# Layer-norm apply split between VectorE and ScalarE, with attention-tail, gather and start-up reordering

A Trainium2 kernel in raw Bass, reviewed for correctness before it was run.

## The reference

~~~python
import numpy as np
import jax
import jax.numpy as jnp
def _softmax(x, axis=-1):
    return jax.nn.softmax(x, axis=axis)
def _gelu(x):
    return jax.nn.gelu(x, approximate=True)
def _silu(x):
    return jax.nn.silu(x)
def _sigmoid(x):
    return jax.nn.sigmoid(x)
def _layernorm(x, axis=-1, eps=1e-05):
    m = jnp.mean(x, axis=axis, keepdims=True)
    v = jnp.var(x, axis=axis, keepdims=True)
    return (x - m) / jnp.sqrt(v + eps)
def _scatter_add(tgt, idx, src, axis=0):
    return tgt.at[idx].add(src)
def _segment_sum(src, seg, n):
    return jax.ops.segment_sum(src, seg, n)
kernel_name = 'mk_prb_d1_jaxref_r8_58298f'
def setup_inputs(seed: int=0):
    np.random.seed(seed)
    _w = jnp.asarray
    def _L0_attn_setup():
        import jax, jax.numpy as jnp
        import numpy as np
        N_HEAD = 16
        key = jax.random.key(seed)
        k1, k2, k3, k4, k5 = jax.random.split(key, 5)
        B, T, C = (8, 256, 128)
        hs = C // N_HEAD
        return {'ids': jax.random.normal(k1, (B, T, C), dtype=jnp.float32), 'qkv_w': jax.random.normal(k2, (3 * hs, C), dtype=jnp.float32) * C ** (-0.5), 'qkv_b': jax.random.normal(k3, (3 * hs,), dtype=jnp.float32) * 0.02, 'proj_w': jax.random.normal(k4, (C, C), dtype=jnp.float32) * C ** (-0.5), 'proj_b': jax.random.normal(k5, (C,), dtype=jnp.float32) * 0.02}
    _L0_attn_in = _L0_attn_setup()
    def _L0_ffn_setup():
        import jax, jax.numpy as jnp
        import numpy as np
        B, T, D, FF, E, TOP_K = (4, 256, 128, 512, 8, 2)
        key = jax.random.key(seed)
        k0, k1, k2, k3 = jax.random.split(key, 4)
        x = jax.random.normal(k0, (B, T, D), dtype=jnp.float32)
        router_w = jax.random.normal(k1, (E, D), dtype=jnp.float32) * D ** (-0.5)
        w1 = jax.random.normal(k2, (E, D, FF), dtype=jnp.float32) * D ** (-0.5)
        w2 = jax.random.normal(k3, (E, FF, D), dtype=jnp.float32) * FF ** (-0.5)
        return {'x': x, 'router_w': router_w, 'w1': w1, 'w2': w2}
    _L0_ffn_in = _L0_ffn_setup()
    _d = {'L0_attn_ids': _L0_attn_in['ids'], 'L0_attn_qkv_w': _L0_attn_in['qkv_w'], 'L0_attn_qkv_b': _L0_attn_in['qkv_b'], 'L0_attn_proj_w': _L0_attn_in['proj_w'], 'L0_attn_proj_b': _L0_attn_in['proj_b'], 'L0_ffn_router_w': _L0_ffn_in['router_w'], 'L0_ffn_w1': _L0_ffn_in['w1'], 'L0_ffn_w2': _L0_ffn_in['w2']}
    _x0 = _d['L0_attn_ids']
    _d['L0_attn_ids'] = jax.random.normal(jax.random.fold_in(jax.random.key(seed), 1), (16, 256, 128), dtype=_x0.dtype)
    del _x0
    return _d
def reference(L0_attn_ids, L0_attn_qkv_w, L0_attn_qkv_b, L0_attn_proj_w, L0_attn_proj_b, L0_ffn_router_w, L0_ffn_w1, L0_ffn_w2):
    def _L0_attn_ref(ids, qkv_w, qkv_b, proj_w, proj_b):
        import jax, jax.numpy as jnp
        import numpy as np
        N_HEAD = 16
        B, T, C = ids.shape
        hs = qkv_w.shape[0] // 3
        qkv = ids @ qkv_w.T + qkv_b
        q, k, v = jnp.split(qkv, 3, axis=-1)
        wei = jnp.einsum('btd,bsd->bts', q, k)
        tril = jnp.tril(jnp.ones((T, T), dtype=bool))
        wei = jnp.where(tril, wei, jnp.float32(0.0))
        out_h = jnp.einsum('bts,bsd->btd', wei, v)
        out = jnp.tile(out_h, (1, 1, N_HEAD))
        return out @ proj_w.T + proj_b
    def _L0_ffn_ref(x, router_w, w1, w2):
        import jax, jax.numpy as jnp
        import numpy as np
        B, T, D, FF, E, TOP_K = (4, 256, 128, 512, 8, 2)
        b, t, d = x.shape
        e, k = (router_w.shape[0], TOP_K)
        xf = x.reshape(-1, d)
        n = xf.shape[0]
        logits = xf @ router_w.T
        topv, topi = jax.lax.top_k(logits, k)
        topw = jax.nn.softmax(topv.astype(jnp.float32), axis=-1).astype(x.dtype)
        idx_flat = topi.reshape(-1)
        w_flat = topw.reshape(-1)
        sort_idx = jnp.argsort(idx_flat)
        src = jnp.repeat(jnp.arange(n), k)
        rev = src[sort_idx]
        sw = w_flat[sort_idx]
        perm = xf[rev]
        chunks = perm.reshape(e, n * k // e, d)
        h = jax.nn.gelu(jnp.einsum('ecd,edf->ecf', chunks, w1), approximate=False)
        y = jnp.einsum('ecf,efd->ecd', h, w2).reshape(n * k, d)
        y = y * sw[:, None]
        out = jnp.zeros((n, d), dtype=x.dtype).at[rev].add(y)
        return out.reshape(b, t, d)
    x = L0_attn_ids
    xn = _layernorm(x, axis=-1)
    x = x + _L0_attn_ref(xn, L0_attn_qkv_w, L0_attn_qkv_b, L0_attn_proj_w, L0_attn_proj_b) + _L0_ffn_ref(xn, L0_ffn_router_w, L0_ffn_w1, L0_ffn_w2)
    return x
_drawn_inputs = setup_inputs
def setup_inputs(seed=0):
    import zlib
    import numpy as np
    out = dict(_drawn_inputs(seed))
    spreads = {}
    factors = {'L0_attn_proj_b': 198.065,
     'L0_ffn_router_w': 8.0,
     'L0_ffn_w1': 7.826,
     'L0_ffn_w2': 7.146,
     'L0_attn_qkv_b': 2.726}
    for name, (base, spread) in spreads.items():
        noise = np.random.default_rng([zlib.crc32(name.encode()), seed]).standard_normal(out[name].shape)
        drawn = base * np.exp(spread * noise) if base else spread * noise
        out[name] = jnp.asarray(drawn.astype(out[name].dtype))
    for name, factor in factors.items():
        out[name] = (out[name] * factor).astype(out[name].dtype)
    return out
~~~

## The kernel before

This version passed the check below.

~~~python
from contextlib import ExitStack
import concourse.bass as bass
from concourse import mybir
ALU = mybir.AluOpType
ACT = mybir.ActivationFunctionType
AX = mybir.AxisListType
F32 = mybir.dt.float32
BF16 = mybir.dt.bfloat16
I32 = mybir.dt.int32
U32 = mybir.dt.uint32
P = 128
EPS = 1e-5
FILL = -3.0e38
class Steps:
    def __init__(self, engine, semaphore):
        self.engine, self.semaphore, self.count, self.base = engine, semaphore, 0, 0
    def end(self, instruction):
        instruction.then_inc(self.semaphore, 1)
        self.count += 1
    def settle(self):
        self.engine.wait_ge(self.semaphore, self.base + self.count)
def layer_program(nc, ids, qkv_w, qkv_b, proj_w, proj_b, router_w, w1, w2, out):
    B, T, D = ids.shape
    HS = qkv_w.shape[0] // 3
    NH = D // HS
    KROW, VROW, RROW = 32, 64, 72
    ROWS = RROW + router_w.shape[0]
    E, _, FF = w1.shape
    N = B * T
    NT = N // P
    TG = 4
    NG = NT // TG
    ITEMS = 2 * NT
    CT = ITEMS // E
    HALF = 512
    HT = HALF // P
    PLACES = 2 * N // P
    EARLY = 2 * CT
    RAMP = 16
    FC = FF // P
    BT = T // P
    PAIRS = B // 2
    assert D == P and T == 2 * P and NG == E and PAIRS == NG and B == 2 * E and CT * P == 2 * HALF and HS == 8 and E == 8
    x_rows = ids.rearrange("b t d -> (b t) d").rearrange("(i p) d -> p i d", p=P)
    out_rows = out.rearrange("b t d -> (b t) d").rearrange("(i p) d -> p i d", p=P)
    xn_dram = nc.dram_tensor("xn_scratch", [N, D], F32).ap()
    xn_rows = xn_dram.rearrange("(i p) d -> p i d", p=P)
    y_dram = nc.dram_tensor("y_scratch", [2 * N, D], F32).ap()
    y_rows = y_dram.rearrange("(k i p) d -> p k i d", k=2, p=P)
    w1_rows = w1.rearrange("e d f -> d e f")
    w2_rows = w2.rearrange("e (c p) d -> p e c d", p=P)
    with ExitStack() as ctx:
        def sb(name, shape, dt=F32):
            return ctx.enter_context(nc.sbuf_tensor(name, shape, dt))
        def sem(name):
            return ctx.enter_context(nc.semaphore(name))
        bank = [ctx.enter_context(nc.psum_tensor(f"bank{n}", [P, 512], F32)) for n in range(8)]
        turn_ps, mid_ps, y_ps, back_ps = bank[0:2], bank[2:4], bank[4:6], bank[6:8]
        x_all = sb("x_all", [P, NT, D])
        base = sb("base", [P, NT, D])
        qkv_t = sb("qkv_t", [P, N])
        logits = sb("logits", [P, NT, E])
        stats = sb("stats", [P, 2, TG, 6])
        mv = sb("mv", [P, 2, TG, 2])
        eps = sb("eps", [P, TG])
        var_eps = sb("var_eps", [P, 2, TG])
        power = sb("power", [P, TG])
        rstd = sb("rstd", [P, 2, TG])
        xn = sb("xn", [P, 2, TG, D])
        xn_t = sb("xn_t", [P, 2, TG * P])
        w_in = sb("w_in", [P, D])
        w_in_t = sb("w_in_t", [P, P])
        in_bias = sb("in_bias", [P, 1])
        proj_in = sb("proj_in", [P, D])
        proj_sum = sb("proj_sum", [P, HS])
        proj_t = sb("proj_t", [P, D])
        out_bias = sb("out_bias", [P, D])
        ident = sb("ident", [P, P])
        not_before = sb("not_before", [P, P], BF16)
        ones = sb("ones", [P, P], BF16)
        lane = sb("lane", [P, 1])
        item_tile = sb("item_tile", [P, ITEMS], BF16)
        prefer = sb("prefer", [P, E])
        best = sb("best", [P, 2, NT])
        hit = sb("hit", [P, 2, NT, E])
        hit_rank = sb("hit_rank", [P, NT])
        choice = sb("choice", [P, 2, NT, E])
        rest = sb("rest", [P, NT, E])
        chosen = sb("chosen", [P, E * NT], BF16)
        through = sb("through", [P, E * NT])
        place = sb("place", [P, E * NT])
        zeros = sb("zeros", [P, E * NT])
        pos = sb("pos", [P, ITEMS])
        pos_i = sb("pos_i", [P, ITEMS], I32)
        lo_i = sb("lo_i", [P, ITEMS], I32)
        hi_i = sb("hi_i", [P, ITEMS], I32)
        lo = sb("lo", [P, ITEMS], BF16)
        hi = sb("hi", [P, ITEMS], BF16)
        late = sb("late", [P, 2 * NT * D])
        y_in = late[:].rearrange("p (k i d) -> p k i d", k=2, i=NT)
        ramp = late[:, 0:P * ITEMS // 2].bitcast(BF16).rearrange("p (h j) -> p h j", j=ITEMS)
        lo_hot = late[:, P * ITEMS // 2:P * ITEMS].bitcast(BF16).rearrange("p (h j) -> p h j", j=ITEMS)
        hi_hot = sb("hi_hot", [P, PLACES, ITEMS], BF16)
        hi_val = sb("hi_val", [P, 2, PLACES, ITEMS], BF16)
        part = sb("part", [P, 2, PLACES])
        item = sb("item", [P, PLACES])
        second = sb("second", [P, PLACES])
        item_u = sb("item_u", [P, PLACES], U32)
        token_u = sb("token_u", [P, PLACES], U32)
        gap = sb("gap", [P, NT])
        weight = sb("weight", [P, 2, NT])
        wsum = sb("wsum", [P, NT])
        w1_s = [sb(f"w1_s{s}", [P, FF]) for s in range(2)]
        w2_s = [sb(f"w2_s{s}", [P, FC, D]) for s in range(2)]
        token_s = [sb(f"token_s{s}", [P, CT], U32) for s in range(2)]
        item_s = [sb(f"item_s{s}", [P, CT], U32) for s in range(2)]
        rows_s = [sb(f"rows_s{s}", [P, CT, D]) for s in range(2)]
        rows_t = sb("rows_t", [P, 2, HALF])
        mid = sb("mid", [P, FC, HALF])
        y_t = sb("y_t", [P, 2, HALF])
        y_s = [sb(f"y_s{s}", [P, CT, D]) for s in range(2)]
        k_s = [sb(f"k_s{s}", [P, 2 * T]) for s in range(2)]
        v_s = [sb(f"v_s{s}", [P, 2 * T]) for s in range(2)]
        vp_s = [sb(f"vp_s{s}", [P, 2 * BT, D]) for s in range(2)]
        wei_s = [[sb(f"wei_s{s}{a}", [P, 3 * P]) for a in range(2)] for s in range(2)]
        x_in = [sem(f"x_in{g}") for g in range(NG)]
        x_ready = sem("x_ready")
        w_in_zero = sem("w_in_zero")
        bias_zero = sem("bias_zero")
        w_in_in = sem("w_in_in")
        small_in = sem("small_in")
        proj_loaded = sem("proj_loaded")
        consts = sem("consts")
        pool_step = sem("pool_step")
        dve_step = sem("dve_step")
        held = sem("held")
        held_pe = sem("held_pe")
        mv_ready = sem("mv_ready")
        var_ready = sem("var_ready")
        rstd_ready = sem("rstd_ready")
        xn_ready = sem("xn_ready")
        xn_stored = [sem(f"xn_stored{s}") for s in range(2)]
        w_in_turned = sem("w_in_turned")
        w_in_ready = sem("w_in_ready")
        proj_summed = sem("proj_summed")
        proj_turned = sem("proj_turned")
        proj_ready = sem("proj_ready")
        xn_turned = sem("xn_turned")
        xn_t_ready = sem("xn_t_ready")
        logits_done = sem("logits_done")
        logits_ready = sem("logits_ready")
        qkv_done = sem("qkv_done")
        qkv_ready = sem("qkv_ready")
        kv_in = [sem(f"kv_in{s}") for s in range(2)]
        chosen_ready = sem("chosen_ready")
        counted = sem("counted")
        gap_ready = sem("gap_ready")
        gap_exp = sem("gap_exp")
        hot_ready = sem("hot_ready")
        listed = sem("listed")
        list_ready = sem("list_ready")
        w_loaded = [sem(f"w_loaded{s}") for s in range(2)]
        gathered = [[sem(f"gathered{s}{c}") for c in range(2)] for s in range(2)]
        scattered = [sem(f"scattered{s}") for s in range(2)]
        rows_turned = sem("rows_turned")
        rows_t_ready = sem("rows_t_ready")
        mid_done = sem("mid_done")
        mid_ready = sem("mid_ready")
        y_t_done = sem("y_t_done")
        y_t_ready = sem("y_t_ready")
        y_turned = sem("y_turned")
        y_ready = sem("y_ready")
        y_free = sem("y_free")
        ramp_start = sem("ramp_start")
        kv_zero = sem("kv_zero")
        proj_zero = sem("proj_zero")
        wei_done = sem("wei_done")
        wei_out = sem("wei_out")
        wei_ready = sem("wei_ready")
        vp_done = sem("vp_done")
        vp_ready = sem("vp_ready")
        att_done = sem("att_done")
        att_out = sem("att_out")
        x_added = sem("x_added")
        scaled = sem("scaled")
        weights_ready = sem("weights_ready")
        out_bias_in = sem("out_bias_in")
        combined = sem("combined")
        out_stored = sem("out_stored")
        block = ctx.enter_context(nc.Block())
        @block.sync
        def _(sp):
            for g in range(NG // 2):
                sp.dma_start(x_all[:, g * TG:(g + 1) * TG, :], x_rows[:, g * TG:(g + 1) * TG, :]).then_inc(x_in[g], 16)
            def keys_values(i, p):
                at = i * (2 * T)
                sp.dma_start(k_s[p][0:HS, :], qkv_t[KROW:KROW + HS, bass.ds(at, 2 * T)]).then_inc(kv_in[p], 16)
                sp.dma_start(v_s[p][0:HS, :], qkv_t[VROW:VROW + HS, bass.ds(at, 2 * T)]).then_inc(kv_in[p], 16)
            sp.wait_ge(kv_zero, 4)
            for s in range(2):
                sp.sem_inc(xn_stored[s], 16)
            AHEAD = 5
            for g in range(-AHEAD, NG):
                if g + AHEAD < NG:
                    sp.wait_ge(x_in[g + AHEAD], 16)
                    sp.sem_inc(x_ready, 1)
                if g >= 0:
                    sp.wait_ge(xn_ready, g + 1)
                    sp.dma_start(xn_rows[:, g * TG:(g + 1) * TG, :], xn[:, g % 2, :, :]).then_inc(xn_stored[g % 2], 16)
                if g in (3, 4):
                    sp.wait_ge(qkv_ready, g - 2)
                    keys_values(g - 3, g - 3)
            for s in range(2):
                sp.dma_start(w1_s[s][:], w1_rows[:, s, :]).then_inc(w_loaded[s], 16)
                sp.dma_start(w2_s[s][:], w2_rows[:, s, :, :]).then_inc(w_loaded[s], 16)
            sp.wait_ge(qkv_ready, NG)
            with sp.Fori(1, PAIRS // 2) as j:
                for p in range(2):
                    sp.wait_ge(vp_done, j * 2 + (p - 1))
                    keys_values(j * 2 + p, p)
            with sp.Fori(0, E // 2 - 1) as it:
                for s in range(2):
                    e = it * 2 + (2 + s)
                    sp.wait_ge(y_t_done, it * 4 + (2 + 2 * s))
                    sp.dma_start(w1_s[s][:], w1_rows[:, bass.ds(e, 1), :]).then_inc(w_loaded[s], 16)
                    sp.dma_start(w2_s[s][:], w2_rows[:, bass.ds(e, 1), :, :]).then_inc(w_loaded[s], 16)
            for s in range(2):
                sp.wait_ge(scattered[s], 16 * CT * E // 2)
            for g in range(NG):
                for k in range(2):
                    sp.dma_start(y_in[:, k, g * TG:(g + 1) * TG, :],
                                 y_rows[:, k, g * TG:(g + 1) * TG, :]).then_inc(x_in[g], 16)
            for g in range(NG):
                sp.wait_ge(combined, g + 1)
                sp.dma_start(out_rows[:, g * TG:(g + 1) * TG, :], base[:, g * TG:(g + 1) * TG, :]).then_inc(out_stored, 16)
            sp.wait_ge(out_stored, 16 * NG)
        @block.gpsimd
        def _(pool):
            step = Steps(pool, pool_step)
            nc.gpsimd.memset(w_in[:], 0.0).then_inc(w_in_zero, 1)
            nc.gpsimd.memset(in_bias[:], 0.0).then_inc(bias_zero, 1)
            nc.gpsimd.memset(power[:], -0.5)
            nc.gpsimd.memset(eps[:], EPS)
            step.end(nc.gpsimd.memset(ident[:], 0.0))
            step.settle()
            nc.gpsimd.affine_select(out=ident[:], in_=ident[:], compare_op=ALU.not_equal, fill=1.0, base=0,
                                    pattern=[[-1, P]], channel_multiplier=1).then_inc(consts, 1)
            nc.gpsimd.iota(ramp[:, 0:RAMP, :], [[1, RAMP], [0, ITEMS]], base=0, channel_multiplier=0,
                           allow_small_or_imprecise_dtypes=True).then_inc(ramp_start, 1)
            for s in range(2):
                nc.gpsimd.memset(k_s[s][:], 0.0).then_inc(kv_zero, 1)
                nc.gpsimd.memset(v_s[s][:], 0.0).then_inc(kv_zero, 1)
            nc.gpsimd.memset(proj_t[:], 0.0).then_inc(proj_zero, 1)
            with pool.Fori(0, NG // 2) as it:
                for s in range(2):
                    g = it * 2 + s
                    pool.wait_ge(mv_ready, g + 1)
                    nc.gpsimd.tensor_tensor(var_eps[:, s, :], mv[:, s, :, 1], eps[:], ALU.add).then_inc(var_ready, 1)
                    pool.wait_ge(var_ready, g + 1)
                    nc.gpsimd.tensor_tensor(rstd[:, s, :], var_eps[:, s, :], power[:], ALU.pow).then_inc(rstd_ready, 1)
            nc.gpsimd.memset(not_before[:], -1.0)
            nc.gpsimd.memset(ones[:], 1.0)
            nc.gpsimd.memset(zeros[:], 0.0)
            nc.gpsimd.iota(item_tile[:], [[1, ITEMS]], base=0, channel_multiplier=0, allow_small_or_imprecise_dtypes=True)
            nc.gpsimd.iota(lane[:], [[0, 1]], base=0, channel_multiplier=1, allow_small_or_imprecise_dtypes=True)
            step.end(nc.gpsimd.iota(prefer[:], [[-1, E]], base=E, channel_multiplier=0,
                                    allow_small_or_imprecise_dtypes=True))
            step.settle()
            nc.gpsimd.affine_select(out=not_before[:], in_=not_before[:], compare_op=ALU.is_ge, fill=0.0,
                                    base=0, pattern=[[-1, P]], channel_multiplier=1).then_inc(consts, 1)
            def mask(i, p):
                for a in range(2):
                    pool.wait_ge(wei_out, i * 2 + (a + 1))
                    pool.sem_inc(held, 1)
                    diagonal = wei_s[p][a][:].rearrange("p (b t) -> p b t", t=P)[:, 0:3:2, :]
                    nc.gpsimd.affine_select(out=diagonal, in_=diagonal, compare_op=ALU.is_ge, fill=0.0, base=0,
                                            pattern=[[0, 2], [1, P]], channel_multiplier=-1).then_inc(wei_ready, 1)
            with pool.Fori(0, PAIRS // 2 - 1) as j:
                for p in range(2):
                    mask(j * 2 + p, p)
            pool.sem_inc(y_free, 2)
            def take_tokens(e, s):
                step.end(nc.gpsimd.tensor_copy(token_s[s][:], token_u[:, bass.ds(e * CT, CT)]))
                step.settle()
                pool.sem_inc(held, 1)
            def gather(s, first=0, end=CT):
                for t in range(first, end):
                    nc.gpsimd.indirect_dma_start(
                        out=rows_s[s][:, t, :], out_offset=None, in_=xn_dram,
                        in_offset=bass.IndirectOffsetOnAxis(ap=token_s[s][:, t:t + 1], axis=0),
                    ).then_inc(gathered[s][t // HT], 16)
            def scatter(e, s):
                step.end(nc.gpsimd.tensor_copy(item_s[s][:], item_u[:, bass.ds(e * CT, CT)]))
                step.settle()
                for c in range(2):
                    pool.wait_ge(y_ready, e * 2 + (c + 3))
                    pool.sem_inc(held, 1)
                    for t in range(c * HT, (c + 1) * HT):
                        nc.gpsimd.indirect_dma_start(
                            out=y_dram, out_offset=bass.IndirectOffsetOnAxis(ap=item_s[s][:, t:t + 1], axis=0),
                            in_=y_s[s][:, t, :], in_offset=None,
                        ).then_inc(scattered[s], 16)
            pool.wait_ge(list_ready, 1)
            for s in range(2):
                pool.wait_ge(xn_stored[s], 16 * (NG // 2 + 1))
            take_tokens(0, 0)
            gather(0, 0, 3)
            mask(PAIRS - 2, 0)
            gather(0, 3, 7)
            mask(PAIRS - 1, 1)
            gather(0, 7, CT)
            take_tokens(1, 1)
            gather(1)
            pool.wait_ge(list_ready, 2)
            def exchange(e, s):
                pool.wait_ge(rows_turned, e * 2 + 2)
                take_tokens(e + 2, s)
                gather(s)
            def confirm(s, count):
                pool.wait_ge(scattered[s], count * (16 * CT))
                pool.sem_inc(y_free, 1)
            exchange(0, 0)
            scatter(0, 0)
            start = step.count
            with pool.Fori(0, (E - 4) // 2) as it:
                step.base = it * 4
                for s in (1, 0):
                    e = it * 2 + (2 - s)
                    exchange(e, s)
                    confirm(1 - s, it + 1)
                    scatter(e, s)
                assert step.count == start + 4
            step.base, step.count = 0, start + 4 * ((E - 4) // 2)
            exchange(E - 3, 1)
            confirm(0, E // 2 - 1)
            scatter(E - 3, 1)
            confirm(1, E // 2 - 1)
            scatter(E - 2, 0)
            scatter(E - 1, 1)
        @block.scalar
        def _(act):
            act.wait_ge(w_in_zero, 1)
            act.dma_start(w_in[0:HS, :], qkv_w[0:HS, :]).then_inc(w_in_in, 16)
            act.dma_start(w_in[KROW:KROW + HS, :], qkv_w[HS:2 * HS, :]).then_inc(w_in_in, 16)
            act.dma_start(w_in[VROW:VROW + HS, :], qkv_w[2 * HS:3 * HS, :]).then_inc(w_in_in, 16)
            act.dma_start(w_in[RROW:ROWS, :], router_w).then_inc(w_in_in, 16)
            for g in range(NG // 2, NG):
                act.dma_start(x_all[:, g * TG:(g + 1) * TG, :], x_rows[:, g * TG:(g + 1) * TG, :]).then_inc(x_in[g], 16)
            act.wait_ge(bias_zero, 1)
            act.dma_start(in_bias[0:HS, :], qkv_b[0:HS].unsqueeze(1)).then_inc(small_in, 16)
            act.dma_start(in_bias[KROW:KROW + HS, :], qkv_b[HS:2 * HS].unsqueeze(1)).then_inc(small_in, 16)
            act.dma_start(in_bias[VROW:VROW + HS, :], qkv_b[2 * HS:3 * HS].unsqueeze(1)).then_inc(small_in, 16)
            act.sem_inc(att_out, 2)
            def xn_t_out(g, s):
                act.wait_ge(xn_turned, g + 3)
                nc.scalar.copy(xn_t[:, s, :], turn_ps[s][:]).then_inc(xn_t_ready, 1)
            def features_out(g, s):
                act.wait_ge(logits_done, g + 1)
                nc.scalar.copy(logits[:, bass.ds(g * TG, TG), :],
                               y_ps[s][:, 0:TG * E].rearrange("p (t c) -> p t c", t=TG)).then_inc(logits_ready, 1)
                act.wait_ge(qkv_done, g + 1)
                nc.scalar.activation(qkv_t[:, bass.ds(g * (TG * P), TG * P)], mid_ps[s][:],
                                     ACT.Identity, bias=in_bias[:, 0:1]).then_inc(qkv_ready, 1)
            xn_t_out(0, 0)
            act.dma_start(proj_in[:], proj_w).then_inc(proj_loaded, 16)
            act.dma_start(out_bias[:], proj_b.unsqueeze(0).to_broadcast([P, D])).then_inc(out_bias_in, 16)
            act.wait_ge(small_in, 48)
            with act.Fori(0, NG // 2 - 1) as it:
                for s in range(2):
                    g = it * 2 + s
                    xn_t_out(g + 1, 1 - s)
                    features_out(g, s)
            xn_t_out(NG - 1, 1)
            features_out(NG - 2, 0)
            features_out(NG - 1, 1)
            act.wait_ge(proj_turned, 1)
            act.wait_ge(proj_zero, 1)
            nc.scalar.copy(proj_t[0:HS, :], back_ps[0][0:HS, 0:P]).then_inc(proj_ready, 1)
            def scores_out(i, p):
                for a in range(2):
                    act.wait_ge(wei_done, i * 2 + (a + 1))
                    nc.scalar.copy(wei_s[p][a][:], turn_ps[a][:, 0:3 * P]).then_inc(wei_out, 1)
            def values_out(i, p):
                act.wait_ge(vp_done, i + 1)
                nc.scalar.copy(vp_s[p][:].rearrange("p t d -> p (t d)"), mid_ps[p][:]).then_inc(vp_ready, 1)
            def attention_out(i, p):
                for a in range(2):
                    act.wait_ge(att_done, i * 2 + (a + 1))
                    nc.scalar.copy(base[:, bass.ds(i * (2 * BT) + a * BT, BT), :],
                                   y_ps[a][:, 0:BT * D].rearrange("p (t d) -> p t d", t=BT)).then_inc(att_out, 1)
            scores_out(0, 0)
            values_out(0, 0)
            with act.Fori(0, PAIRS // 2 - 1) as j:
                for p in range(2):
                    i = j * 2 + p
                    scores_out(i + 1, 1 - p)
                    values_out(i + 1, 1 - p)
                    attention_out(i, p)
            scores_out(PAIRS - 1, 1)
            values_out(PAIRS - 1, 1)
            attention_out(PAIRS - 2, 0)
            attention_out(PAIRS - 1, 1)
            act.wait_ge(gap_ready, 1)
            nc.scalar.activation(gap[:], gap[:], ACT.Exp).then_inc(gap_exp, 1)
            with act.Fori(0, E) as e:
                for c in range(2):
                    for f in range(FC):
                        act.wait_ge(mid_done, e * (2 * FC) + (c * FC + f + 1))
                        nc.scalar.activation(mid[:, f, :], mid_ps[f % 2][:], ACT.Gelu).then_inc(mid_ready, 1)
            act.wait_ge(weights_ready, 1)
            for g in range(NG):
                act.wait_ge(x_in[g], 48)
                for i in range(g * TG, (g + 1) * TG):
                    last = nc.scalar.activation(y_in[:, 0, i, :], y_in[:, 0, i, :], ACT.Copy, scale=weight[:, 0, i:i + 1])
                last.then_inc(scaled, 1)
        @block.vector
        def _(dve):
            step = Steps(dve, dve_step)
            def statistics(g, s):
                dve.wait_ge(x_ready, g + 1)
                for t in range(TG):
                    nc.vector.bn_stats(stats[:, s, t, :], x_all[:, bass.ds(g * TG + t, 1), :].squeeze(1))
                dve.drain()
                for t in range(TG):
                    last = nc.vector.bn_aggr(mv[:, s, t, :], stats[:, s, t, :])
                last.then_inc(mv_ready, 1)
            def normalise(g, s, it):
                dve.wait_ge(rstd_ready, g + 1)
                dve.wait_ge(xn_stored[s], it * 16 + 16)
                dve.wait_ge(xn_turned, g + 1)
                for t in range(TG):
                    last = nc.vector.tensor_scalar(xn[:, s, t, :], x_all[:, bass.ds(g * TG + t, 1), :].squeeze(1),
                                                   mv[:, s, t, 0:1], rstd[:, s, t:t + 1], ALU.subtract, ALU.mult)
                last.then_inc(xn_ready, 1)
            statistics(0, 0)
            dve.wait_ge(w_in_turned, 1)
            nc.vector.tensor_copy(w_in_t[:], mid_ps[0][:, 0:P]).then_inc(w_in_ready, 1)
            with dve.Fori(0, NG // 2 - 1) as it:
                for s in range(2):
                    g = it * 2 + s
                    statistics(g + 1, 1 - s)
                    normalise(g, s, it)
            dve.wait_ge(proj_loaded, 16)
            nc.vector.tensor_reduce(proj_sum[:], proj_in[:].rearrange("c (h d) -> c d h", h=NH), AX.X,
                                    ALU.add).then_inc(proj_summed, 1)
            statistics(NG - 1, 1)
            normalise(NG - 2, 0, NG // 2 - 1)
            normalise(NG - 1, 1, NG // 2 - 1)
            dve.wait_ge(ramp_start, 1)
            n = RAMP
            while n < P:
                step.end(nc.vector.tensor_scalar(ramp[:, n:2 * n, :], ramp[:, 0:n, :], float(n), None, ALU.add))
                step.settle()
                n *= 2
            dve.wait_ge(consts, 2)
            dve.wait_ge(logits_ready, NG)
            per_token = [P, NT, E]
            for k, left in enumerate((logits[:], rest[:])):
                step.end(nc.vector.tensor_reduce(best[:, k, :], left, AX.X, ALU.max))
                step.settle()
                step.end(nc.vector.tensor_tensor(hit[:, k, :, :], left,
                                                 best[:, k, :].unsqueeze(2).to_broadcast(per_token), ALU.is_equal))
                step.settle()
                step.end(nc.vector.tensor_tensor(hit[:, k, :, :], hit[:, k, :, :],
                                                 prefer[:].unsqueeze(1).to_broadcast(per_token), ALU.mult))
                step.settle()
                step.end(nc.vector.tensor_reduce(hit_rank[:], hit[:, k, :, :], AX.X, ALU.max))
                step.settle()
                step.end(nc.vector.tensor_tensor(choice[:, k, :, :], hit[:, k, :, :],
                                                 hit_rank[:].unsqueeze(2).to_broadcast(per_token), ALU.is_equal))
                step.settle()
                if k == 0:
                    step.end(nc.vector.scalar_tensor_tensor(rest[:], choice[:, 0, :, :], FILL, logits[:], ALU.mult,
                                                            ALU.add))
                    step.settle()
            nc.vector.tensor_tensor(chosen[:].rearrange("p (e i) -> p i e", e=E), choice[:, 0, :, :],
                                    choice[:, 1, :, :], ALU.add).then_inc(chosen_ready, 1)
            nc.vector.tensor_tensor(gap[:], best[:, 1, :], best[:, 0, :], ALU.subtract).then_inc(gap_ready, 1)
            dve.wait_ge(counted, 1)
            step.end(nc.vector.tensor_tensor_scan(through[:], back_ps[1][:, 0:NT * E], zeros[:], 0.0, ALU.add, ALU.add))
            step.settle()
            step.end(nc.vector.tensor_tensor(place[:], through[:], back_ps[0][:, 0:NT * E], ALU.add))
            step.settle()
            by_expert = place[:].rearrange("p (e i) -> p i e", e=E)
            for k in range(2):
                step.end(nc.vector.tensor_tensor(hit[:, k, :, :], choice[:, k, :, :], by_expert, ALU.mult))
            step.settle()
            step.end(nc.vector.tensor_reduce(pos[:], hit[:].rearrange("p k i e -> p (k i) e"), AX.X, ALU.add))
            step.settle()
            step.end(nc.vector.tensor_copy(pos_i[:], pos[:]))
            step.settle()
            nc.vector.tensor_scalar(lo_i[:], pos_i[:], P - 1, None, ALU.bitwise_and)
            step.end(nc.vector.tensor_scalar(hi_i[:], pos_i[:], 7, None, ALU.logical_shift_right))
            step.settle()
            nc.vector.tensor_copy(lo[:], lo_i[:])
            step.end(nc.vector.tensor_copy(hi[:], hi_i[:]))
            step.settle()
            def high_parts(a, b):
                n = b - a
                hot = hi_hot[:, a:b, :]
                step.end(nc.vector.tensor_tensor(hot, ramp[:, a:b, :], hi[:].unsqueeze(1).to_broadcast([P, n, ITEMS]),
                                                 ALU.is_equal))
                step.settle()
                nc.vector.tensor_scalar(hi_val[:, 0, a:b, :], hot, lane[:, 0:1], None, ALU.mult)
                return nc.vector.tensor_tensor(hi_val[:, 1, a:b, :], hot,
                                               item_tile[:].unsqueeze(1).to_broadcast([P, n, ITEMS]), ALU.mult)
            def list_out(a, b, ps):
                n = b - a
                step.end(nc.vector.tensor_copy(part[:, :, a:b], ps[:, 0:2 * n].rearrange("p (v h) -> p v h", v=2)))
                step.settle()
                step.end(nc.vector.scalar_tensor_tensor(item[:, a:b], part[:, 1, a:b], float(P), part[:, 0, a:b],
                                                        ALU.mult, ALU.add))
                step.settle()
                nc.vector.tensor_copy(item_u[:, a:b], item[:, a:b])
                step.end(nc.vector.tensor_scalar(second[:, a:b], item[:, a:b], float(N), -float(N), ALU.is_ge, ALU.mult))
                step.settle()
                nc.vector.tensor_tensor(token_u[:, a:b], item[:, a:b], second[:, a:b], ALU.add).then_inc(list_ready, 1)
            high_parts(0, EARLY)
            for k in range(2):
                items = slice(k * NT, (k + 1) * NT)
                nc.vector.tensor_tensor(lo_hot[:, :, items], ramp[:, :, items],
                                        lo[:, items].unsqueeze(1).to_broadcast([P, P, NT]), ALU.is_equal).then_inc(hot_ready, 1)
            dve.wait_ge(listed, 1)
            list_out(0, EARLY, back_ps[0])
            high_parts(EARLY, PLACES).then_inc(hot_ready, 1)
            dve.wait_ge(listed, 2)
            list_out(EARLY, PLACES, back_ps[1])
            dve.sem_inc(y_ready, 2)
            def rows_out(e, c):
                dve.wait_ge(rows_turned, e * 2 + (c + 1))
                nc.vector.tensor_copy(rows_t[:, c, :], turn_ps[c][:]).then_inc(rows_t_ready, 1)
            def expert(e, s, more):
                part_of_base = base[:, bass.ds(e * TG, TG), :]
                nc.vector.tensor_tensor(part_of_base, part_of_base, x_all[:, bass.ds(e * TG, TG), :],
                                        ALU.add).then_inc(x_added, 1)
                for c in range(2):
                    dve.wait_ge(y_t_done, e * 2 + (c + 1))
                    nc.vector.tensor_copy(y_t[:, c, :], y_ps[c][:]).then_inc(y_t_ready, 1)
                    if c == 1 and more:
                        rows_out(e + 1, 0)
                        rows_out(e + 1, 1)
                    if c == 1:
                        dve.wait_ge(x_added, e + 1)
                        nc.vector.tensor_tensor(part_of_base, part_of_base,
                                                out_bias[:].unsqueeze(1).to_broadcast([P, TG, D]), ALU.add)
                    dve.wait_ge(y_turned, e * 2 + (c + 1))
                    dve.wait_ge(y_free, e + 1)
                    nc.vector.tensor_copy(y_s[s][:, c * HT:(c + 1) * HT, :].rearrange("p t d -> p (t d)"),
                                          back_ps[c][:]).then_inc(y_ready, 1)
            rows_out(0, 0)
            rows_out(0, 1)
            dve.wait_ge(att_out, B + 2)
            dve.wait_ge(out_bias_in, 16)
            with dve.Fori(0, E // 2 - 1) as it:
                for s in range(2):
                    expert(it * 2 + s, s, True)
            expert(E - 2, 0, True)
            expert(E - 1, 1, False)
            dve.wait_ge(gap_exp, 1)
            step.end(nc.vector.tensor_scalar(wsum[:], gap[:], 1.0, None, ALU.add))
            step.settle()
            step.end(nc.vector.reciprocal(weight[:, 0, :], wsum[:]))
            step.settle()
            nc.vector.tensor_tensor(weight[:, 1, :], gap[:], weight[:, 0, :], ALU.mult).then_inc(weights_ready, 1)
            dve.wait_ge(weights_ready, 1)
            for g in range(NG):
                part_of_base = base[:, g * TG:(g + 1) * TG, :]
                dve.wait_ge(x_in[g], 48)
                for i in range(g * TG, (g + 1) * TG):
                    last = nc.vector.scalar_tensor_tensor(base[:, i, :], y_in[:, 1, i, :], weight[:, 1, i:i + 1],
                                                          base[:, i, :], ALU.mult, ALU.add)
                step.end(last)
                step.settle()
                dve.wait_ge(scaled, g + 1)
                nc.vector.tensor_tensor(part_of_base, part_of_base, y_in[:, 0, g * TG:(g + 1) * TG, :],
                                        ALU.add).then_inc(combined, 1)
        @block.tensor
        def _(pe):
            pe.wait_ge(consts, 1)
            def keep_busy(count):
                with pe.Fori(0, count):
                    pe.matmul(back_ps[1][:, 0:P], ident[:], ident[:], start=True, stop=True)
            keep_busy(10)
            pe.wait_ge(w_in_in, 64)
            pe.transpose(mid_ps[0][:, 0:P], w_in[:], ident[:]).then_inc(w_in_turned, 1)
            pe.sem_inc(xn_turned, 2)
            def turn_group(g, s):
                pe.wait_ge(xn_ready, g + 1)
                for t in range(TG):
                    last = pe.transpose(turn_ps[s][:, t * P:(t + 1) * P], xn[:, s, t, :], ident[:])
                last.then_inc(xn_turned, 1)
            def features(g, s):
                pe.wait_ge(xn_t_ready, g + 1)
                for t in range(TG):
                    last = pe.matmul(y_ps[s][:, t * E:(t + 1) * E], xn_t[:, s, t * P:(t + 1) * P],
                                     w_in_t[:, RROW:ROWS], start=True, stop=True)
                last.then_inc(logits_done, 1)
                pe.matmul(mid_ps[s][:], w_in_t[:], xn_t[:, s, :],
                          start=True, stop=True).then_inc(qkv_done, 1)
            keep_busy(8)
            turn_group(0, 0)
            pe.wait_ge(w_in_ready, 1)
            with pe.Fori(0, NG // 2 - 1) as it:
                for s in range(2):
                    g = it * 2 + s
                    turn_group(g + 1, 1 - s)
                    features(g, s)
            turn_group(NG - 1, 1)
            features(NG - 2, 0)
            pe.wait_ge(proj_summed, 1)
            pe.transpose(back_ps[0][0:HS, 0:P], proj_sum[:], ident[:]).then_inc(proj_turned, 1)
            features(NG - 1, 1)
            def scores(i, p, j):
                pe.wait_ge(kv_in[p], j * 32 + 32)
                for a in range(2):
                    at = i * (2 * T) + a * T
                    keys = k_s[p][:, a * T:(a + 1) * T]
                    pe.matmul(turn_ps[a][:, 0:T], keys[:, 0:P], qkv_t[:, bass.ds(at, T)], start=True, stop=True)
                    pe.matmul(turn_ps[a][:, T:T + P], keys[:, P:T], qkv_t[:, bass.ds(at + P, P)],
                              start=True, stop=True).then_inc(wei_done, 1)
            def project_values(i, p):
                for t in range(2 * BT):
                    last = pe.matmul(mid_ps[p][:, t * D:(t + 1) * D], v_s[p][:, t * P:(t + 1) * P], proj_t[:],
                                     start=True, stop=True)
                last.then_inc(vp_done, 1)
            def weigh_values(i, p):
                pe.wait_ge(vp_ready, i + 1)
                for a in range(2):
                    pe.wait_ge(wei_ready, i * 2 + (a + 1))
                    pe.wait_ge(att_out, i * 2 + (a + 1))
                    wei, values = wei_s[p][a], vp_s[p]
                    pe.matmul(y_ps[a][:, 0:D], wei[:, 0:P], values[:, a * BT, :], start=True, stop=True)
                    pe.matmul(y_ps[a][:, D:2 * D], wei[:, P:T], values[:, a * BT, :], start=True, stop=False)
                    pe.matmul(y_ps[a][:, D:2 * D], wei[:, T:T + P], values[:, a * BT + 1, :],
                              start=False, stop=True).then_inc(att_done, 1)
            def attention(i, p, j):
                pe.wait_ge(wei_out, i * 2 + 2)
                scores(i + 1, 1 - p, j + p)
                project_values(i + 1, 1 - p)
                weigh_values(i, p)
            def more_attention(first, end):
                with pe.Fori(first, end) as j:
                    for p in range(2):
                        attention(j * 2 + p, p, j)
            def list_items(a, b, ps):
                for t in range(ITEMS):
                    if a == 0 and t % NT == 0:
                        pe.wait_ge(hot_ready, t // NT + 1)
                    last = pe.matmul(ps[:, 0:2 * (b - a)], lo_hot[:, :, t], hi_val[:, :, a:b, t],
                                     start=t == 0, stop=t == ITEMS - 1)
                last.then_inc(listed, 1)
            pe.wait_ge(qkv_ready, NG)
            scores(0, 0, 0)
            pe.wait_ge(proj_ready, 1)
            project_values(0, 0)
            attention(0, 0, 0)
            pe.wait_ge(chosen_ready, 1)
            pe.matmul(back_ps[0][:, 0:NT * E], not_before[:], chosen[:], start=True, stop=True)
            pe.matmul(back_ps[1][:, 0:NT * E], ones[:], chosen[:], start=True, stop=True).then_inc(counted, 1)
            attention(1, 1, 0)
            more_attention(1, 2)
            list_items(0, EARLY, back_ps[0])
            more_attention(2, PAIRS // 2 - 1)
            pe.wait_ge(wei_out, 2 * (PAIRS - 1))
            scores(PAIRS - 1, 1, PAIRS // 2 - 1)
            project_values(PAIRS - 1, 1)
            pe.wait_ge(hot_ready, 3)
            list_items(EARLY, PLACES, back_ps[1])
            weigh_values(PAIRS - 2, 0)
            weigh_values(PAIRS - 1, 1)
            def turn_rows(e, s, c, it):
                pe.wait_ge(gathered[s][c], it * (16 * HT) + 16 * HT)
                for t in range(HT):
                    last = pe.transpose(turn_ps[c][:, t * P:(t + 1) * P], rows_s[s][:, c * HT + t, :], ident[:])
                last.then_inc(rows_turned, 1)
            def up(e, s, c):
                pe.wait_ge(rows_t_ready, e * 2 + (c + 1))
                for f in range(FC):
                    if f >= 2:
                        pe.wait_ge(mid_ready, e * (2 * FC) + (FC * c + f - 1))
                    pe.matmul(mid_ps[f % 2][:], w1_s[s][:, f * P:(f + 1) * P], rows_t[:, c, :],
                              start=True, stop=True).then_inc(mid_done, 1)
            def down(e, s, c):
                for f in range(FC):
                    pe.wait_ge(mid_ready, e * (2 * FC) + (FC * c + f + 1))
                    last = pe.matmul(y_ps[c][:], w2_s[s][:, f, :], mid[:, f, :], start=f == 0, stop=f == FC - 1)
                last.then_inc(y_t_done, 1)
            def turn_back(e, s, c):
                pe.wait_ge(y_t_ready, e * 2 + (c + 1))
                pe.wait_ge(y_ready, e * 2 + (c + 1))
                for t in range(HT):
                    last = pe.transpose(back_ps[c][:, t * P:(t + 1) * P], y_t[:, c, t * P:(t + 1) * P], ident[:])
                last.then_inc(y_turned, 1)
            def expert(e, s, it, more):
                pe.wait_ge(w_loaded[s], it * 32 + 32)
                up(e, s, 0)
                down(e, s, 0)
                up(e, s, 1)
                turn_back(e, s, 0)
                down(e, s, 1)
                if more:
                    for c in range(2):
                        turn_rows(e + 1, 1 - s, c, it + s)
                turn_back(e, s, 1)
            for c in range(2):
                turn_rows(0, 0, c, 0)
            pe.wait_ge(att_out, B + 2)
            with pe.Fori(0, E // 2 - 1) as it:
                for s in range(2):
                    expert(it * 2 + s, s, it, True)
            expert(E - 2, 0, E // 2 - 1, True)
            expert(E - 1, 1, E // 2 - 1, False)
_INS = ["L0_attn_ids", "L0_attn_qkv_w", "L0_attn_qkv_b", "L0_attn_proj_w", "L0_attn_proj_b",
        "L0_ffn_router_w", "L0_ffn_w1", "L0_ffn_w2"]
def kernel(**inputs):
    import numpy as np
    import concourse.bacc as bacc
    from concourse.bass_utils import run_bass_kernel_spmd
    nc = bacc.Bacc("TRN2", target_bir_lowering=False, num_devices=1)
    arrays, args = {}, []
    for name in _INS:
        a = np.ascontiguousarray(inputs[name])
        arrays[f"in_{name}"] = a
        args.append(nc.dram_tensor(f"in_{name}", a.shape, mybir.dt.from_np(a.dtype), kind="ExternalInput").ap())
    shape = inputs["L0_attn_ids"].shape
    result = nc.dram_tensor("out_rows", shape, F32, kind="ExternalOutput").ap()
    layer_program(nc, *args, result)
    run = run_bass_kernel_spmd(nc, [arrays], core_ids=[0])
    return run.results[0]["out_rows"]
~~~

## The change

The layer-norm phase is paced by VectorE, so the fourth tile of every group of four moves to ScalarE as one Identity activation with scale `rstd` and bias `-mean*rstd`. GpSimd computes that bias as `shift` right after `rstd`, and two new semaphores, `shift_ready` and `xn_last_ready`, connect the engines. The SP queue now waits for the zeroed key and value buffers only when it first fills them. The end of attention uses the ordinary `attention` step before the second item listing, the first gathers are split so the last masks run sooner, and the PE warm-up is shorter.

~~~diff
--- before.py
+++ after.py
@@ -39,8 +39,9 @@
     RAMP = 16
     FC = FF // P
     BT = T // P
     PAIRS = B // 2
+    VECTOR_TILES = 3
     assert D == P and T == 2 * P and NG == E and PAIRS == NG and B == 2 * E and CT * P == 2 * HALF and HS == 8 and E == 8
     x_rows = ids.rearrange("b t d -> (b t) d").rearrange("(i p) d -> p i d", p=P)
     out_rows = out.rearrange("b t d -> (b t) d").rearrange("(i p) d -> p i d", p=P)
     xn_dram = nc.dram_tensor("xn_scratch", [N, D], F32).ap()
@@ -63,8 +64,9 @@
         stats = sb("stats", [P, 2, TG, 6])
         mv = sb("mv", [P, 2, TG, 2])
         eps = sb("eps", [P, TG])
         var_eps = sb("var_eps", [P, 2, TG])
+        shift = sb("shift", [P, 2])
         power = sb("power", [P, TG])
         rstd = sb("rstd", [P, 2, TG])
         xn = sb("xn", [P, 2, TG, D])
         xn_t = sb("xn_t", [P, 2, TG * P])
@@ -138,8 +140,10 @@
         mv_ready = sem("mv_ready")
         var_ready = sem("var_ready")
         rstd_ready = sem("rstd_ready")
         xn_ready = sem("xn_ready")
+        shift_ready = sem("shift_ready")
+        xn_last_ready = sem("xn_last_ready")
         xn_stored = [sem(f"xn_stored{s}") for s in range(2)]
         w_in_turned = sem("w_in_turned")
         w_in_ready = sem("w_in_ready")
         proj_summed = sem("proj_summed")
@@ -195,9 +199,8 @@
             def keys_values(i, p):
                 at = i * (2 * T)
                 sp.dma_start(k_s[p][0:HS, :], qkv_t[KROW:KROW + HS, bass.ds(at, 2 * T)]).then_inc(kv_in[p], 16)
                 sp.dma_start(v_s[p][0:HS, :], qkv_t[VROW:VROW + HS, bass.ds(at, 2 * T)]).then_inc(kv_in[p], 16)
-            sp.wait_ge(kv_zero, 4)
             for s in range(2):
                 sp.sem_inc(xn_stored[s], 16)
             AHEAD = 5
             for g in range(-AHEAD, NG):
@@ -205,9 +208,12 @@
                     sp.wait_ge(x_in[g + AHEAD], 16)
                     sp.sem_inc(x_ready, 1)
                 if g >= 0:
                     sp.wait_ge(xn_ready, g + 1)
+                    sp.wait_ge(xn_last_ready, g + 1)
                     sp.dma_start(xn_rows[:, g * TG:(g + 1) * TG, :], xn[:, g % 2, :, :]).then_inc(xn_stored[g % 2], 16)
+                if g == 3:
+                    sp.wait_ge(kv_zero, 4)
                 if g in (3, 4):
                     sp.wait_ge(qkv_ready, g - 2)
                     keys_values(g - 3, g - 3)
             for s in range(2):
@@ -257,8 +263,13 @@
                     pool.wait_ge(mv_ready, g + 1)
                     nc.gpsimd.tensor_tensor(var_eps[:, s, :], mv[:, s, :, 1], eps[:], ALU.add).then_inc(var_ready, 1)
                     pool.wait_ge(var_ready, g + 1)
                     nc.gpsimd.tensor_tensor(rstd[:, s, :], var_eps[:, s, :], power[:], ALU.pow).then_inc(rstd_ready, 1)
+                    pool.wait_ge(rstd_ready, g + 1)
+                    pool.sem_inc(held, 1)
+                    nc.gpsimd.tensor_scalar(shift[:, s:s + 1], mv[:, s, TG - 1, 0:1], rstd[:, s, TG - 1:TG], -1.0,
+                                            ALU.mult, ALU.mult).then_inc(shift_ready, 1)
+                    pool.wait_ge(xn_last_ready, g + 1)
             nc.gpsimd.memset(not_before[:], -1.0)
             nc.gpsimd.memset(ones[:], 1.0)
             nc.gpsimd.memset(zeros[:], 0.0)
             nc.gpsimd.iota(item_tile[:], [[1, ITEMS]], base=0, channel_multiplier=0, allow_small_or_imprecise_dtypes=True)
@@ -303,13 +314,13 @@
             pool.wait_ge(list_ready, 1)
             for s in range(2):
                 pool.wait_ge(xn_stored[s], 16 * (NG // 2 + 1))
             take_tokens(0, 0)
-            gather(0, 0, 3)
+            gather(0, 0, 2)
             mask(PAIRS - 2, 0)
-            gather(0, 3, 7)
+            gather(0, 2, 5)
             mask(PAIRS - 1, 1)
-            gather(0, 7, CT)
+            gather(0, 5, CT)
             take_tokens(1, 1)
             gather(1)
             pool.wait_ge(list_ready, 2)
             def exchange(e, s):
@@ -350,8 +361,15 @@
             act.dma_start(in_bias[0:HS, :], qkv_b[0:HS].unsqueeze(1)).then_inc(small_in, 16)
             act.dma_start(in_bias[KROW:KROW + HS, :], qkv_b[HS:2 * HS].unsqueeze(1)).then_inc(small_in, 16)
             act.dma_start(in_bias[VROW:VROW + HS, :], qkv_b[2 * HS:3 * HS].unsqueeze(1)).then_inc(small_in, 16)
             act.sem_inc(att_out, 2)
+            def normalise_last(g, s, it):
+                act.wait_ge(shift_ready, g + 1)
+                act.wait_ge(xn_stored[s], it * 16 + 16)
+                act.wait_ge(xn_turned, g + 1)
+                nc.scalar.activation(xn[:, s, TG - 1, :], x_all[:, bass.ds(g * TG + TG - 1, 1), :].squeeze(1),
+                                     ACT.Identity, bias=shift[:, s:s + 1],
+                                     scale=rstd[:, s, TG - 1:TG]).then_inc(xn_last_ready, 1)
             def xn_t_out(g, s):
                 act.wait_ge(xn_turned, g + 3)
                 nc.scalar.copy(xn_t[:, s, :], turn_ps[s][:]).then_inc(xn_t_ready, 1)
             def features_out(g, s):
@@ -360,16 +378,19 @@
                                y_ps[s][:, 0:TG * E].rearrange("p (t c) -> p t c", t=TG)).then_inc(logits_ready, 1)
                 act.wait_ge(qkv_done, g + 1)
                 nc.scalar.activation(qkv_t[:, bass.ds(g * (TG * P), TG * P)], mid_ps[s][:],
                                      ACT.Identity, bias=in_bias[:, 0:1]).then_inc(qkv_ready, 1)
+            normalise_last(0, 0, 0)
             xn_t_out(0, 0)
+            normalise_last(1, 1, 0)
             act.dma_start(proj_in[:], proj_w).then_inc(proj_loaded, 16)
             act.dma_start(out_bias[:], proj_b.unsqueeze(0).to_broadcast([P, D])).then_inc(out_bias_in, 16)
             act.wait_ge(small_in, 48)
             with act.Fori(0, NG // 2 - 1) as it:
                 for s in range(2):
                     g = it * 2 + s
                     xn_t_out(g + 1, 1 - s)
+                    normalise_last(g + 2, s, it + 1)
                     features_out(g, s)
             xn_t_out(NG - 1, 1)
             features_out(NG - 2, 0)
             features_out(NG - 1, 1)
@@ -427,12 +448,13 @@
             def normalise(g, s, it):
                 dve.wait_ge(rstd_ready, g + 1)
                 dve.wait_ge(xn_stored[s], it * 16 + 16)
                 dve.wait_ge(xn_turned, g + 1)
-                for t in range(TG):
+                for t in range(VECTOR_TILES):
                     last = nc.vector.tensor_scalar(xn[:, s, t, :], x_all[:, bass.ds(g * TG + t, 1), :].squeeze(1),
                                                    mv[:, s, t, 0:1], rstd[:, s, t:t + 1], ALU.subtract, ALU.mult)
                 last.then_inc(xn_ready, 1)
+                dve.wait_ge(shift_ready, g + 1)
             statistics(0, 0)
             dve.wait_ge(w_in_turned, 1)
             nc.vector.tensor_copy(w_in_t[:], mid_ps[0][:, 0:P]).then_inc(w_in_ready, 1)
             with dve.Fori(0, NG // 2 - 1) as it:
@@ -579,14 +601,15 @@
             pe.wait_ge(consts, 1)
             def keep_busy(count):
                 with pe.Fori(0, count):
                     pe.matmul(back_ps[1][:, 0:P], ident[:], ident[:], start=True, stop=True)
-            keep_busy(10)
+            keep_busy(8)
             pe.wait_ge(w_in_in, 64)
             pe.transpose(mid_ps[0][:, 0:P], w_in[:], ident[:]).then_inc(w_in_turned, 1)
             pe.sem_inc(xn_turned, 2)
             def turn_group(g, s):
                 pe.wait_ge(xn_ready, g + 1)
+                pe.wait_ge(xn_last_ready, g + 1)
                 for t in range(TG):
                     last = pe.transpose(turn_ps[s][:, t * P:(t + 1) * P], xn[:, s, t, :], ident[:])
                 last.then_inc(xn_turned, 1)
             def features(g, s):
@@ -660,14 +683,11 @@
             attention(1, 1, 0)
             more_attention(1, 2)
             list_items(0, EARLY, back_ps[0])
             more_attention(2, PAIRS // 2 - 1)
-            pe.wait_ge(wei_out, 2 * (PAIRS - 1))
-            scores(PAIRS - 1, 1, PAIRS // 2 - 1)
-            project_values(PAIRS - 1, 1)
+            attention(PAIRS - 2, 0, PAIRS // 2 - 1)
             pe.wait_ge(hot_ready, 3)
             list_items(EARLY, PLACES, back_ps[1])
-            weigh_values(PAIRS - 2, 0)
             weigh_values(PAIRS - 1, 1)
             def turn_rows(e, s, c, it):
                 pe.wait_ge(gathered[s][c], it * (16 * HT) + 16 * HT)
                 for t in range(HT):
~~~

## The check

The check is the build for the chip, then a run in the instruction-level simulator with its race detector on. The run must end, and the outputs must be finite and agree with the reference within bounds. The ways it can end:

A. it passes
B. a data race: two accesses to the same memory (SBUF, PSUM or DRAM) that nothing orders, a PSUM bank conflict among them
C. a semaphore race: a wait that different increments can meet, or an increment or clear that is not ordered with a wait and can change what the wait sees
D. deadlock or hang: instructions wait on each other for ever, whether the build finds the cycle, the simulator stops, or the run times out
E. NaN or inf turns up in an output or on the way
F. wrong values: finite, but they differ from the reference by more than the check allows
G. a read of memory that was never written or still holds another tile's data, or an access out of bounds
H. the build refuses the kernel: no space, an operand or instruction that the hardware rules do not allow, or a check of the builder such as low-precision accumulation
I. the chip stops the program with an error

## The review, before the run

**`xn`.** DVE writes tiles 0–2 (`range(VECTOR_TILES)`) and ACT writes tile `TG - 1`, so the byte ranges are disjoint. Both readers wait on both writers: SP and PE each have `wait_ge(xn_ready, g + 1)` and `wait_ge(xn_last_ready, g + 1)`. For reuse, `normalise_last` waits `xn_stored[s] >= it*16+16` and `xn_turned >= g+1`, as DVE does. At g=2 these are 32 (the SP seed plus store 0) and 3 (the PE seed plus turn 0). Store g+2 needs both ready counts, so two stores never share a semaphore in flight.

**Coverage.** ACT calls g=0, g=1, then `normalise_last(g + 2, s, it + 1)` for g=0..5. That gives 0..7 once each, with the right parity and `it`. `xn_last_ready` reaches 8, which is Pool's last wait.

**`rstd`, `shift`, `mv`.**
- Pool writes slot s again for g+2. ACT's read is closed by `pool.wait_ge(xn_last_ready, g + 1)`.
- DVE's read of `rstd` is closed because `mv_ready` g+3 comes from `statistics(g+2)`, which follows `normalise(g)` on DVE.
- Pool's new late read of `mv[:, s, TG - 1, 0:1]` could race with `statistics(g+2)`. The trailing `dve.wait_ge(shift_ready, g + 1)` closes it.
- Pool's own read of `rstd` after the pow is behind `pool.wait_ge(rstd_ready, g + 1)`.
- ACT's read of `x_all` is ordered through `x_ready`, `mv_ready` and `shift_ready`.

**Deadlock in the first phase.** Write NL for `normalise_last` and XT for `xn_t_out`.
- ACT runs NL0, XT0, NL1, then XT(g+1), NL(g+2), features_out(g).
- NL(g) needs Pool(g), which needs NL(g-1) and statistics(g). DVE reaches statistics(g) after normalise(g-2).
- XT(g-1), just ahead of NL(g), needs turn(g-1), hence normalise(g-1) and NL(g-1). Every dependency is on an earlier step.
- SP at g=3 waits `qkv_ready` 1, from features_out(0). ACT issues that before NL3, which store 3 already needed. At g=4, features_out(1) precedes NL4.
- NL4 needs stores 0 and 2, both issued before SP stops at g=3.

**`kv_zero`.** It still precedes the first `keys_values`, the only SP writes to `k_s` and `v_s`. Nothing else relied on the early wait: `proj_t`, `ramp` and the constants have their own semaphores.

**Attention tail.** PAIRS=8.
- `attention(6, 0, 3)` waits `wei_out` 14, then runs `scores(7, 1, 3)` with `kv_in[1] >= 128`. These match the old lines.
- `weigh_values(6)` now comes before the second listing and needs `wei_ready` 14 from `mask(6)`. Pool reaches that after `list_ready` 1, which needs only `listed` 1, issued by PE earlier. `mask(6)` needs nothing from the second listing, so there is no cycle.
- `hot_ready` 3 still guards `hi_val` and `back_ps[1]`. `weigh_values(7)` still precedes `turn_rows`, so `turn_ps` reuse stays ordered.

**Gathers.** 0–2, 2–5 and 5–8 cover eight tiles. `t // HT` still gives four increments of 16 per semaphore.

**Build.** `shift` costs 8 bytes per partition; the total is near 190 KiB of about 208. Two semaphores are added. The scalar pointers are `[P,1]` fp32. Mixing a pointer and an immediate in `tensor_scalar` is ordinary. The subtraction in `g * TG + TG - 1` on a loop expression is a form the older code does not use; the value peaks at 31, inside NT=32.

**Numerics.** ScalarE's affine step is one fp32 fused multiply-add (Trainium skill, "ScalarE: Activation LUTs"), so tile 3 differs from `(x-mean)*rstd` by about 1e-7. Router logits have a spread near 8, so the smallest second-to-third gap over 4096 tokens is around 7e-4. A routing flip is very unlikely.

**Least trusted.** The reuse of `mv`, `rstd` and `shift` across three engines deserves the least trust; each pair has a wait quoted above.

A 86%, B 4%, C 1%, D 3%, E 0.5%, F 1.5%, G 1%, H 2.5%, I 0.5%

Forecast: A

## The result

The version passed the check.

## An earlier try

An earlier version of this change failed with a data race:

~~~text
RaceCondition: Single-core race (core 0)
WRITE(mv) without proper synchronization with prior op READ(mv) which is Pool instruction #20, but this WRITE is only synchronized with Pool instructions through #19.
Prior Instruction I-257 :  PL TensorScalarPtr out=[dt.float32@shift_set:[[2, 128], [1, 1]]] in=[dt.float32@mv_set+6:[[16, 128], [1, 1]], dt.float32@rstd_set+3:[[8, 128], [1, 1]], -1] op0=AluOpType.mult reverse0=False op1=AluOpType.mult reverse1=False apply_transpose=False is_tensor_scalar_addr=False is_scalar_tensor_tensor=False is_tensor_tensor_scan=False negate_second_output=False  update:S[shift_ready]++1
Current Instruction I-1222 : DVE BNStatsAggregate out=[dt.float32@mv_set+6:[[16, 128], [1, 2]]] in=[dt.float32@stats_set+18:[[48, 128], [1, 6]]]  update:S[mv_ready]++1
~~~

From that version to this one:

~~~diff
--- before.py
+++ after.py
@@ -268,6 +268,7 @@
                     pool.sem_inc(held, 1)
                     nc.gpsimd.tensor_scalar(shift[:, s:s + 1], mv[:, s, TG - 1, 0:1], rstd[:, s, TG - 1:TG], -1.0,
                                             ALU.mult, ALU.mult).then_inc(shift_ready, 1)
+                    pool.wait_ge(xn_last_ready, g + 1)
             nc.gpsimd.memset(not_before[:], -1.0)
             nc.gpsimd.memset(ones[:], 1.0)
             nc.gpsimd.memset(zeros[:], 0.0)
@@ -452,6 +453,7 @@
                     last = nc.vector.tensor_scalar(xn[:, s, t, :], x_all[:, bass.ds(g * TG + t, 1), :].squeeze(1),
                                                    mv[:, s, t, 0:1], rstd[:, s, t:t + 1], ALU.subtract, ALU.mult)
                 last.then_inc(xn_ready, 1)
+                dve.wait_ge(shift_ready, g + 1)
             statistics(0, 0)
             dve.wait_ge(w_in_turned, 1)
             nc.vector.tensor_copy(w_in_t[:], mid_ps[0][:, 0:P]).then_inc(w_in_ready, 1)
~~~

## Which parts matter

Each of these was run through the same check:

- the change without its part at lines 261 to 311 (from `nc.gpsimd.memset(not_before[:], -1.0)`) of the kernel before: deadlocked ("DeadlockException: Deadlock detected! / simulate(): machine quiescent with 15 timeline(s) still parked — deadlock: /   core 0 I-1175: parked on SemWait { wait: SyncWait { sync_type: semaphore, id: 123, ant_name: Some("shift_ready"), wait_mode: sem_ge_reg, wait_value: None, wait_reg: Some("DVE_tmp_1097") }, receive_overhead_ns: 11 }")
- the change without its part at lines 354 to 372 (from `def xn_t_out(g, s):`) of the kernel before: deadlocked ("DeadlockException: Deadlock detected! / simulate(): machine quiescent with 14 timeline(s) still parked — deadlock: /   core 0 I-1184: parked on SemWait { wait: SyncWait { sync_type: semaphore, id: 121, ant_name: Some("rstd_ready"), wait_mode: sem_ge_reg, wait_value: None, wait_reg: Some("DVE_tmp_1057") }, receive_overhead_ns: 11 }")

## Why

**`mv` across DVE and Pool.** This is the place the runs decide most directly. `shift` makes Pool read `mv` a second time, at `mv[:, s, TG - 1, 0:1]`, after `rstd_ready` has already been raised. In the earlier try, the only Pool semaphore that DVE waited for in `normalise` was `rstd_ready`. It could then go on to `statistics(g + 2, s)`, which writes the same slot.

The detector named that pair. The Pool `TensorScalarPtr` reads `mv_set+6`, the DVE `BNStatsAggregate` writes `mv_set+6`, and DVE was synchronised with Pool only through the instruction before the read. Offset 6 is slot 0, tile 3. The line that orders the pair now is `dve.wait_ge(shift_ready, g + 1)` at the end of `normalise`, because `shift_ready` is raised by the reading instruction itself.

**`rstd` and `shift` across Pool and ACT.** ACT reads both in `normalise_last(g)`, and Pool overwrites them for g+2. Without `pool.wait_ge(xn_last_ready, g + 1)`, Pool's write is ordered only after `statistics(g + 2)`, through `mv_ready`. DVE gets there after `normalise(g)`, whose `xn_turned >= g + 1` includes the seed of 2 and so covers PE's turn of group g-2. That reaches ACT's work on group g-2 and not on group g.

By reading, dropping this wait would be a second race. It was not run alone: the earlier try lacked both lines, and its report names only `mv`.

**`xn`.** DVE fills tiles 0–2 and ACT fills tile 3. SP and PE each wait on `xn_ready` and on `xn_last_ready`. ACT repeats DVE's reuse waits, `act.wait_ge(xn_stored[s], it * 16 + 16)` and `act.wait_ge(xn_turned, g + 1)`. Omitting a reader's second wait would let it read tile 3 early; that is not run.

**The new chain must have every link.**
- *Pool part left out.* DVE's waits for group 0 in `normalise` come first, and `dve.wait_ge(shift_ready, g + 1)` ends it. The only raiser is Pool's `tensor_scalar`, which is gone, so the wait cannot be met. The run shows a DVE wait parked on `shift_ready`. The same run also left out the gather regrouping.
- *ACT part left out.* Pool raises `rstd_ready` and `shift_ready` to 1 for group 0, then stops at `pool.wait_ge(xn_last_ready, g + 1)`, whose only raiser is the missing `normalise_last`. DVE finishes `normalise(0)` and later waits for `rstd_ready` 2 in `normalise(1)`. Pool would raise that only after the wait it is parked on. The run shows a DVE wait parked on `rstd_ready`.

**No cycle in the full version.** `normalise_last(g)` needs Pool's group g, which needs `normalise_last(g-1)`. ACT issues these as 0, 1, then `normalise_last(g + 2, s, it + 1)` for g from 0 to 5, so each group appears once. The call stands ahead of `features_out(g, s)`, but it needs nothing from that step. SP's stop at g=3 needs `features_out(0)`, which ACT issues before `normalise_last(3)`.

**Attention tail.** `weigh_values(PAIRS - 2, 0)` now precedes the second listing. It needs `mask(PAIRS - 2, 0)`, which Pool reaches after `list_ready` 1. Of the two listings, that depends on the first alone, which PE has already issued.

**Not settled.** No run removes one of the two added waits alone. No run tests the `kv_zero` move, the gather split, the warm-up count or the tail order separately. The pass confirms that the outputs agree within bounds, but it prints no error size.

## On a chip

The pass does not show whether the split saves time on a chip, or how near the router's decisions come to flipping there; no chip run is shown. The ScalarE affine step is described as one single-rounding fused multiply-add measured on trn2 (Trainium skill, "ScalarE: Activation LUTs"), which supports a tiny numerical difference for tile 3 but does not measure this kernel.

## The review in hindsight

The forecast of A was right. The deciding step was: "Pool's new late read of `mv[:, s, TG - 1, 0:1]` could race with `statistics(g+2)`. The trailing `dve.wait_ge(shift_ready, g + 1)` closes it." That is the pair the earlier try failed on, and the line added on DVE is the one the review quoted.

The review also tied ACT's reads of `rstd` and `shift` to `pool.wait_ge(xn_last_ready, g + 1)`, the other line added since the earlier try. Its coverage step counted `normalise_last` over all eight groups, and its deadlock walk followed the SP stops at g=3 and g=4, which fits the run ending.

It stated, rightly, that the Pool wait closes the reuse; it did not need to show that no older wait already did. Following `xn_turned` with its seed of 2 shows that the older chain reaches only group g-2, so by reading the wait is needed. The routing-gap estimate is a rough figure that no run measured.

## What to carry to other kernels

When work moves to another engine, list every new read of a double-buffered operand and find the wait that holds back its next writer. A late extra read of an old input, made after its first ready signal has been raised, is easily left uncovered. Take the ordering from a semaphore raised by the reading instruction itself, by a later compute instruction of the same engine, or by an instruction that has waited for such a semaphore; a `sem_inc` that merely follows the read in program order may fire before the read is done. Then count each new semaphore's raises against its waits over all trips, since one missing producer can stop the whole chain.
